# A change to a kernel

A Trainium2 kernel in raw Bass. Each change is traced through the code before it is run; then its result is given, and at the end why.

## The inputs

From the reference program:

~~~python
kernel_name = 'mk_prb_d2_jaxref_r4_8b3d3a'
~~~

The reference program's inputs, by name, type and shape:

~~~text
L0_attn_x: float32 [8, 1024, 256]
L0_attn_Wq: float32 [256, 256]
L0_attn_Wk: float32 [256, 256]
L0_attn_Wv: float32 [256, 256]
L0_attn_Wo: float32 [256, 256]
L0_ffn_W_gate: float32 [256, 8]
L0_ffn_b_gate: float32 [8]
L0_ffn_W1: float32 [8, 256, 256]
L0_ffn_b1: float32 [8, 256]
L0_ffn_W2: float32 [8, 256, 256]
L0_ffn_b2: float32 [8, 256]
L1_attn_Wq: float32 [256, 256]
L1_attn_Wk: float32 [256, 256]
L1_attn_Wv: float32 [256, 256]
L1_attn_Wo: float32 [256, 256]
L1_attn_bo: float32 [256]
L1_ffn_We: float32 [8, 256, 256]
L1_ffn_be: float32 [8, 256]
L1_ffn_Wg: float32 [256, 8]
L1_ffn_bg: float32 [8]
~~~

## The kernel

This version passes the check below. Parts that the changes do not touch are left out, as marked.

~~~python
from contextlib import ExitStack
import concourse.bass as bass
from concourse import mybir
F32 = mybir.dt.float32
BF16 = mybir.dt.bfloat16
ALU = mybir.AluOpType
ACT = mybir.ActivationFunctionType
AX_X = mybir.AxisListType.X
P = 128
BANK = 512
NB, T, D = 8, 1024, 256
H, DH = 16, 16
E = 8
GR = 16
EPS = 1e-5
TINY = 1e-12
LOWEST = -3.0e38
LAYERS = 2
NT = T // P
KD = D // P
GH = 4
NG = H // GH
HS = 32
VW = DH + 1
VROW = H * VW + HS - VW
CH = T // BANK
STACK = 6 * DH
Q_PARTS = (0, 0, 0, 1, 1, 2)
K_PARTS = (0, 1, 2, 0, 1, 0)
MROWS = 2
SROWS = STACK + MROWS
HT = NT // CH
NSETS = CH * NG
UNITS = [(n, k) for n in range(NSETS) for k in range((n // NG + 1) * HT)]
NU = len(UNITS)
FIRST = [next(u for u in range(NU) if UNITS[u][0] == n) for n in range(NSETS)]
LAST = [max(u for u in range(NU) if UNITS[u][0] == n) for n in range(NSETS)]
DRAIN = 4
def pieces_of(n):
    c = n % NSETS // NG
    return [(j, t, a, min(a + BANK, (t + 1) * P)) for a in range(0, (c + 1) * BANK, BANK)
            for j in range(GH) for t in range(c * HT, (c + 1) * HT)]
NPIECES = ([4] * 8 + [0] * 2 + [6, 6, 6, 7, 7] + [5] * 6 + [2] + [5] * 4 + [4] * 3 + [4] * 8 + [0]
           + [4] * 4 + [0] + [4] * 4 + [0])
STREAM = [(n, k) for n in range(2, NSETS + 2) for k in range(len(pieces_of(n)))]
assert len(NPIECES) == NU and sum(NPIECES) == len(STREAM)
BEFORE_TURN = 3
TURNS = {}
# ... lines 49 to 51 left out
QUANTA = CH * E * KD
LAG = 3
NHALVES = 2 * QUANTA + LAG
CHUNK_HALVES = QUANTA + LAG
X_FULL = 25
def spread(first, last, count, light):
    n = [1 if s in light else 0 for s in range(first, last + 1)]
    rest, free = count - sum(n), [k for k, a in enumerate(n) if a == 0]
    for m, k in enumerate(free):
        n[k] = (m + 1) * rest // len(free) - m * rest // len(free)
    return n
HALVES = ([0] * 3 + spread(3, X_FULL, CHUNK_HALVES, (3, 4, 5, 6, 7, 8, 9))
          + spread(X_FULL + 1, NU + 2, NHALVES - CHUNK_HALVES, (30, 31, 32, 33, 45)))
assert len(HALVES) == NU + 3 and sum(HALVES) == NHALVES and max(HALVES) <= 2
OT0, Y0 = LAST[NG - 1] + 3, X_FULL + 2
LN0, XT0, PROJ0, V0 = Y0 + 1, Y0 + 2, (30, 31, 32, 33), (45, 45, 46, 47)
GATES, GATE_ROWS = (0, 12), (2, 14)
GATE_PARTS, GATE_PACE = 13, 2
LN1, XT1, PROJ1, V1 = 4, 5, (6, 6, 7, 7), (8, 9, 10, 11)
OT1, Y1 = LAST[NSETS - 1] + 3, LAST[NSETS - 1] + 4
WB_FIRST = (3, 18)
NP = 2 * KD
def now(l, s):
    return [(0, NU + s), (1, s)] if l == 1 and s < DRAIN else [(l, s)]
def unit(l, s):
    return s if l >= 0 and 0 <= s < NU else None
def bundle(l, s):
    if not 0 <= s < NU:
        return []
    a = sum(NPIECES[:s])
    return [(n, k) for n, k in STREAM[a:a + NPIECES[s]] if l >= 0 or n >= NSETS]
def turned(l, s):
    n = TURNS.get(s)
    return n if n is not None and (l >= 0 or n >= NSETS) else None
def halves(l, s):
    return [(r, sum(HALVES[:d]) + m) for r, d in now(l, s) if r >= 0 and 0 <= d < len(HALVES)
            for m in range(HALVES[d])]
def begun(l, s):
    return [(r, p // 2) for r, p in halves(l, s) if p % 2 == 1 and p < 2 * QUANTA]
def experts_done(l, s):
    return [(r, (p - LAG) // QUANTA) for r, p in halves(l, s) if p >= LAG and (p - LAG + 1) % QUANTA == 0]
def ends_set(s):
    return LAST.index(s) if s in LAST else None
def projections(l, s):
    return ([(1, n, l) for n, at_step in enumerate(PROJ1) if at_step == s and l >= 0]
            + [(0, n, l + 1) for n, at_step in enumerate(PROJ0) if at_step == s])
def value_tiles(l, s):
    return ([(HT + n, l) for n, at_step in enumerate(V1) if at_step == s and l >= 0]
            + [(n, l + 1) for n, at_step in enumerate(V0) if at_step == s])
def unit_cols(u):
    n, k = UNITS[u]
    c = n // NG
    a = max(c * BANK, k * P)
    return a, (c + 1) * BANK - a
def is_diag(u):
    n, k = UNITS[u]
    return k >= n // NG * HT
DIAG_NO = {u: n for n, u in enumerate(u for u in range(NU) if is_diag(u))}
NDIAG = len(DIAG_NO)
BEFORE = [(-1, s) for s in range(LN0, NU)]
BODY = [(l, s) for l in range(LAYERS) for s in range(NU + (DRAIN if l == LAYERS - 1 else 0))]
def uses():
    mx, st, begin = {}, {}, {}
    for part in (BEFORE, BODY):
# ... lines 116 to 149 left out
MX, ST, BEGIN = uses()
LOOP_MX, LOOP_ST = BEGIN[0]
NMX, NST = len(MX) - LOOP_MX, len(ST) - LOOP_ST
assert LOOP_MX % 2 == LOOP_ST % 2 == NMX % 2 == NST % 2 == 0
NY = 2 * CH
def attention_moe_kernel(nc, A, out):
    ctx = ExitStack()
    with ctx:
        def sb(name, shape, dt=F32):
            return ctx.enter_context(nc.sbuf_tensor(name, shape, dt))
        def sem(name):
            return ctx.enter_context(nc.semaphore(name))
# ... lines 162 to 173 left out
        parts = sb("parts", [P, KD, 2, 3, BANK], BF16)
        rest = sb("rest", [P, 2, BANK])
        k_first = sb("k_first", [P, NG, GH, BANK], BF16)
        k_second = sb("k_second", [P, 2, GH, BANK], BF16)
# ... lines 178 to 185 left out
        gateT = sb("gateT", [P, T])
        hid = sb("hid", [P, 2, BANK])
        hs = sb("hs", [P, 3, BANK])
        wb = sb("wb", [P, 4, BANK])
        mask = sb("mask", [P, BANK], BF16)
        junk = sb("junk", [P, 4])
        ident = sb("ident", [P, P])
        identb = sb("identb", [P, P], BF16)
# ... lines 194 to 197 left out
        half = sb("half", [P, NT])
        rmax = sb("rmax", [P, 2, GH * HT])
        rmax0 = sb("rmax0", [P, GH * HT])
        mrest = sb("mrest", [P, GH * HT])
        mparts = sb("mparts", [P, MROWS * GH * HT], BF16)
# ... lines 203 to 208 left out
        gate = sb("gate", [P, NT, GR])
        cgt = sb("cgt", [P, HT, E, E])
        cge = sb("cge", [P, HT, E, E])
        earlier = sb("earlier", [P, E, E])
        qk_dram = nc.dram_tensor("qk_parts", (CH, KD, 2, 3, P, BANK), BF16, kind="Internal").ap()
        gate_dram = nc.dram_tensor("gate_rows", (CH, E, BANK), F32, kind="Internal").ap()
        def bank(name):
            return ctx.enter_context(nc.psum_tensor(name, [P, BANK], F32))
# ... lines 217 to 220 left out
        py = [bank(f"py{n}") for n in range(2)]
        w_attn = [sem(f"w_attn{l}") for l in range(LAYERS)]
        w_moe = [sem(f"w_moe{l}") for l in range(LAYERS)]
        consts = sem("consts")
# ... lines 225 to 229 left out
        mx_read = sem("mx_read")
        st_full = sem("st_full")
        st_read = sem("st_read")
        parts_ready = sem("parts_ready")
        qk_stored = [sem(f"qk_stored{n}") for n in range(KD)]
# ... lines 235 to 240 left out
        gate_stored = [sem(f"gate_stored{c}") for c in range(CH)]
        wb_loaded = [sem(f"wb_loaded{n}") for n in range(4)]
        msplit_ready = sem("msplit_ready")
# ... lines 244 to 249 left out
        hs_ready = sem("hs_ready")
# ... lines 251 to 256 left out
        dve_done = sem("dve_done")
        pool_done = sem("pool_done")
        block = ctx.enter_context(nc.Block())
        def at(i, l, per_round, n):
            return i * (LAYERS * per_round) + (l * per_round + n)
        def apart(eng):
            eng.sem_inc(waits_passed, 1)
        def mx_no(i, *key):
            return i * NMX + MX[key]
        def st_no(i, *key):
            return i * NST + ST[key]
        def mx_done(i, *key):
            return mx_no(i, *key) + 3
        def st_done(i, *key):
            return st_no(i, *key) + 3
        def own_chain(eng, s, per_iter):
            count, before = [0], [0]
            def link(i, ins):
                count[0] += 1
                ins.then_inc(s, 1)
                eng.wait_ge(s, i * per_iter + (before[0] + count[0]))
                apart(eng)
            def enter_loop():
                before[0], count[0] = count[0], 0
            def leave_loop():
                assert count[0] == per_iter, (count, per_iter)
            return link, enter_loop, leave_loop
        @block.sync
        def _(sp):
            def load(dst, src, s):
                sp.dma_start(dst, src).then_inc(s, 16)
            def load_attention(l):
                load(wqk[l][:, 0], A["wk"][l].rearrange("(k p) n -> p k n", p=P), w_attn[l])
                load(wqk[l][:, 1], A["wq"][l].rearrange("(k p) n -> p k n", p=P), w_attn[l])
                load(wvg[l][:], A["wvg"][l].rearrange("(k p) n -> p k n", p=P), w_attn[l])
                load(wo[l][:], A["wo"][l].rearrange("(k p) n -> p k n", p=P), w_attn[l])
                load(wbias[l][:], A["wbias"][l], w_attn[l])
                load(bg[l][:], A["bg"][l].partition_broadcast(P), w_attn[l])
            def load_x(b, c):
                sp.dma_start(x[:, c * HT:(c + 1) * HT],
                             A["x"][b].rearrange("(c t p) d -> c p t d", p=P, c=CH)[c]).then_inc(x_loaded[c], 16)
            def store_result(i, c):
                sp.dma_start(out[i].rearrange("(c t p) d -> c p t d", p=P, c=CH)[c], result).then_inc(stored[c], 16)
            def store_parts(i, l, c):
                for tile in range(KD):
                    for q in range(2):
                        sp.wait_ge(parts_ready, at(i, l, CH * NP, 2 + c * NP + tile * 2 + q + 1))
                        apart(sp)
                        sp.dma_start(qk_dram[c, tile, q].rearrange("a p t -> p a t"),
                                     parts[:, tile, q]).then_inc(qk_stored[tile], 16)
            def load_stack(i, l, n, q, buf, s):
                c, g = n // NG, n % NG
                sp.wait_ge(qk_stored[g // 2], at(i, l, CH * 32, (c + 1) * 32))
                apart(sp)
                row = (g % 2) * GH * DH
                src = qk_dram[c, g // 2, q, :, row:row + GH * DH, :].rearrange("a (h d) t -> a d h t", d=DH)
                for m, a in enumerate((K_PARTS, Q_PARTS)[q]):
                    sp.dma_start(buf[m * DH:(m + 1) * DH], src[a]).then_inc(s, 16)
            def scores_done(i, l, n):
                sp.wait_ge(st_read, st_done(i, l, "unit", LAST[n], GH - 1))
                apart(sp)
            def load_q(i, l, n):
                load_stack(i, l, n, 1, qs[:, n % NG], q_loaded[n % NG])
            def load_k(i, l, n):
                if n < NG:
                    load_stack(i, l, n, 0, k_first[:, n], k_first_loaded[n])
                else:
                    load_stack(i, l, n, 0, k_second[:, n % 2], k_second_loaded[n % 2])
            def load_maxima(i, l, n):
                sp.wait_ge(mx_read, mx_done(i, l, "turn", n))
                apart(sp)
                for a in range(MROWS):
                    row = qs[STACK + a:STACK + a + 1, n % NG].rearrange("p h (n q) -> p (h n) q", q=P)
                    sp.dma_start(row, mT[a * GH * HT:(a + 1) * GH * HT, :]).then_inc(mrow_loaded, 16)
            def store_gates(i, l, c):
                sp.wait_ge(hs_ready, at(i, l, QUANTA, 2))
                apart(sp)
                sp.wait_ge(mx_read, mx_done(i, l, "gateT", c))
                apart(sp)
                sp.dma_start(gate_dram[c], gateT[0:E, c * BANK:(c + 1) * BANK]).then_inc(gate_stored[c], 16)
            def next_batch(i, c):
                sp.wait_ge(mx_read, mx_done(i, LAYERS - 1, "y", 2 * c + 1))
                apart(sp)
                load_x((i + 1) % NB, c)
                store_result(i, c)
            for c in range(CH):
                sp.sem_inc(stored[c], 1)
                load_x(0, c)
            load_attention(0)
            store_parts(0, 0, 0)
            for n in range(NG):
                load_q(0, 0, n)
                load_k(0, 0, n)
            for n in range(2):
                load_maxima(0, -1, NSETS + n)
            with sp.Fori(0, NB) as i:
                for l in range(LAYERS):
                    store_gates(i, l, 0)
                    load_maxima(i, l, 2)
                    store_parts(i, l, 1)
                    scores_done(i, l, 0)
                    load_q(i, l, 4)
                    load_k(i, l, 4)
                    scores_done(i, l, 1)
                    load_q(i, l, 5)
                    load_k(i, l, 5)
                    load_maxima(i, l, 3)
                    scores_done(i, l, 2)
                    load_q(i, l, 6)
                    store_gates(i, l, 1)
                    load_maxima(i, l, 4)
                    scores_done(i, l, 3)
                    load_q(i, l, 7)
                    load_maxima(i, l, 5)
                    scores_done(i, l, 4)
                    load_k(i, l, 6)
                    if l == LAYERS - 1:
                        next_batch(i, 0)
                    load_maxima(i, l, 6)
                    scores_done(i, l, 5)
                    load_k(i, l, 7)
                    store_parts(i, l + 1, 0)
                    for n in range(2):
                        load_q(i, l + 1, n)
                        load_k(i, l + 1, n)
                    load_maxima(i, l, 7)
                    scores_done(i, l, 6)
                    load_q(i, l + 1, 2)
                    load_k(i, l + 1, 2)
# ... lines 386 to 391 left out
            for c in range(CH):
                sp.wait_ge(stored[c], 1 + 16 * NB)
                sp.wait_ge(x_loaded[c], 16 * (NB + 1))
        @block.gpsimd
        def _(pool):
            link, enter_loop, leave_loop = own_chain(pool, pool_done, LAYERS * (CH + 3 * NSETS))
            def then(ins):
                link(0, ins)
            pool.memset(half[:], -0.5).then_inc(parts_ready, 2)
            pool.memset(mask[:], 0.0).then_inc(hs_ready, 2)
            for m in (ident, identb, v, gateT, gate):
                then(pool.memset(m[:], 0.0))
            then(pool.memset(earlier[:], 0.0))
            pool.wait_ge(hs_ready, 2)
            for m in (ident, identb):
                then(pool.affine_select(out=m[:], in_=m[:], compare_op=ALU.not_equal, fill=1.0, base=0,
                                        pattern=[[-1, P]], channel_multiplier=1))
            tri = mask[:, BANK - P:BANK]
            then(pool.affine_select(out=tri, in_=tri, compare_op=ALU.is_ge, fill=LOWEST, base=0,
                                    pattern=[[-1, P]], channel_multiplier=1))
            then(pool.affine_select(out=earlier[:], in_=earlier[:], compare_op=ALU.is_ge, fill=1.0, base=0,
                                    pattern=[[-1, E], [1, E]], channel_multiplier=0))
            ones = v[:, :, 0:H * VW].rearrange("p t (h d) -> p t h d", d=VW)[:, :, :, DH:VW]
            then(pool.memset(ones, 1.0))
            then(pool.memset(k_first[STACK:P], 1.0))
            then(pool.memset(k_second[STACK:P], 1.0))
            then(pool.memset(gate[:, :, E:E + 1], 1.0))
            pool.wait_ge(parts_ready, 2)
            pool.memset(mrest[:], 0.0).then_inc(consts, 1)
            def deviations(i, l, c):
                ts = slice(c * HT, (c + 1) * HT)
                pool.wait_ge(stat_ready, at(i, l, CH, c + 1))
                apart(pool)
                link(i, pool.tensor_scalar(rstd[:, ts], mv[:, ts, 1], EPS, None, ALU.add))
                pool.tensor_tensor(rstd[:, ts], rstd[:, ts], half[:, 0:HT], ALU.pow).then_inc(rstd_ready, 1)
            def split_maxima(i, l, n):
                pool.wait_ge(mx_read, mx_done(i, l, "max", n, len(pieces_of(n)) - 1))
                apart(pool)
                m = GH * HT
                link(i, pool.tensor_scalar(mrest[:], rmax[:, n % 2], -1.0, None, ALU.mult))
                link(i, pool.tensor_copy(mparts[:, 0:m], mrest[:]))
                link(i, pool.tensor_tensor(mrest[:], mrest[:], mparts[:, 0:m], ALU.subtract))
                pool.tensor_copy(mparts[:, m:2 * m], mrest[:]).then_inc(msplit_ready, 1)
            def spread_gates(i, l, n):
                c = n // E
                if n % E == 0:
                    pool.wait_ge(gate_stored[c], at(i, l, 16, 16))
                    apart(pool)
                last = 2 * (n - 4) + 2 if n >= 4 else 0
                pool.wait_ge(hs_ready, at(i, l, QUANTA, 2 + last))
                apart(pool)
                pool.dma_start(wb[:, n % 4], gate_dram[c, n % E].partition_broadcast(P)
                               ).then_inc(wb_loaded[n % 4], 16)
            def gate_rows(i, l, q):
                c, e, k = q // (E * KD), q // KD % E, q % KD
                n = c * E + e
                pool.wait_ge(wb_loaded[n % 4], at(i, l, 64, 16 * (n // 4 + 1)))
                pool.wait_ge(hs_used, at(i, l, QUANTA, q + 1))
                if l == 0:
                    pool.wait_ge(h_read, i * QUANTA + (q + 2))
                    src = hid[:, q % 2]
                else:
                    src = xnT[:, k, c * BANK:(c + 1) * BANK]
                pool.tensor_tensor(hs[:, (l * QUANTA + q) % 3], src, wb[:, n % 4], ALU.mult).then_inc(hs_ready, 1)
            spread_at = {}
            for l in range(LAYERS):
                for n in range(CH * E):
                    free = 0
                    if n >= 4:
                        free = next(s for s in range(NU) if (l, 2 * (n - 4) + 1) in begun(l, s))
                    spread_at.setdefault((l, max(free, WB_FIRST[n // E])), []).append(n)
            def step(i, l, s):
                if turned(l, s) is not None:
                    split_maxima(i, l, turned(l, s))
                if s == XT1 and l >= 0:
                    deviations(i, l, 1)
                if s == XT0:
                    deviations(i, l + 1, 0)
                for r, q in begun(l, s):
                    gate_rows(i, r, q)
                if unit(l, s) is not None and is_diag(s):
                    pool.wait_ge(st_read, st_done(i, l, "unit", s, GH - 1))
                    apart(pool)
                    tri = probs[:, s % 2, :, 0:P]
                    pool.affine_select(out=tri, in_=tri, compare_op=ALU.is_ge, fill=0.0, base=0,
                                       pattern=[[0, GH], [1, P]], channel_multiplier=-1).then_inc(masked, 1)
                for c, n, r in projections(l, s - 1):
                    pool.wait_ge(mid_ready, at(i, r, CH * NP, c * NP + n + 1))
                    pool.tensor_tensor(parts[:, n // 2, n % 2, 2], rest[:, n % 2], parts[:, n // 2, n % 2, 1],
                                       ALU.subtract).then_inc(parts_ready, 1)
                for n in spread_at.get((l, s), []):
                    spread_gates(i, l, n)
            for l, s in BEFORE:
                step(0, l, s)
            enter_loop()
            with pool.Fori(0, NB) as i:
# ... lines 488 to 491 left out
        def _(act):
            act.wait_ge(consts, 1)
            for col, (s, n) in enumerate(((st_read, 2), (h_read, 1), (o_read, 1))):
                act.activation(graw[:, 0, col:col + 1], half[:, 0:1], ACT.Exp).then_inc(s, n)
            load = lambda dst, src, s: act.dma_start(dst, src).then_inc(s, 16)
            for dst, src in ((w1, A["w1"]), (w2, A["w2"])):
                load(dst[:], src.rearrange("e (k p) n -> p e k n", p=P), w_moe[0])
# ... lines 499 to 506 left out
            def full(i, *key):
                act.wait_ge(st_full, st_no(i, *key) + 1)
                return pst[ST[key] % 2]
            def exponentials(i, l, s, j):
                w = unit_cols(s)[1]
                if j == 0:
                    act.wait_ge(probs_used, at(i, l, NU, s + 1))
                ps = full(i, l, "unit", s, j)
                act.activation(probs[:, s % 2, j, 0:w], ps[:, 0:w], ACT.Exp, scale=DH ** -0.5).then_inc(st_read, 1)
            def hidden(i, l, p):
                if l == 0 and p % 2 == 1 and p < 2 * QUANTA:
                    q = p // 2
                    act.wait_ge(h_full, i * QUANTA + (q + 1))
                    act.wait_ge(hs_ready, at(i, 0, QUANTA, q + 1))
                    act.wait_ge(w_moe[0], 48)
                    act.activation(hid[:, q % 2], ph[:], ACT.Relu,
                                   bias=b1[:, q // KD % E, q % KD:q % KD + 1]).then_inc(h_read, 1)
            def step(i, l, s):
                work = halves(l, s)
                for r, p in work[:1]:
                    hidden(i, r, p)
                if unit(l, s) is not None:
                    exponentials(i, l, s, 0)
                if l == 1 and s in GATES:
                    c = GATES.index(s)
                    act.wait_ge(logits_ready, i * CH + (c + 1))
                    act.activation(graw[:, c * HT:(c + 1) * HT], gs[:, c * HT:(c + 1) * HT],
                                   ACT.Exp).then_inc(gexp_ready, 1)
                for r, d in now(l, s):
                    n = ends_set(d - 1)
                    if r >= 0 and n is not None:
                        act.wait_ge(probs_used, at(i, r, NU, 2 + d))
                        act.activation(oraw[:], po[:], ACT.Copy).then_inc(o_read, 1)
                if unit(l, s) is not None:
                    exponentials(i, l, s, 1)
                for r, p in work[1:]:
                    hidden(i, r, p)
                if unit(l, s) is not None:
                    exponentials(i, l, s, 2)
                if unit(l, s) is not None:
                    exponentials(i, l, s, 3)
                for c, n, r in projections(l, s - 1):
                    act.wait_ge(mx_read, mx_done(i, l, "proj", c, n))
                    act.activation(parts[:, n // 2, n % 2, 1], rest[:, n % 2], ACT.Copy).then_inc(mid_ready, 1)
                for r, d in now(l, s):
                    for c, at_step in enumerate((OT0, OT1)):
                        if r >= 0 and d == at_step:
                            if (r, c) in ((0, 0), (1, 1)):
                                act.wait_ge(stored[1 - c], i * 16 + (1 + 16 * c))
                            for k in range(KD):
                                ps = full(i, r, "oT", c, k)
                                act.activation(attn[:, k], ps[:], ACT.Copy).then_inc(st_read, 1)
                    for c, at_step in enumerate((XT0, XT1)):
                        if d == at_step and (r >= 0 or c == 0):
                            for k in range(KD):
                                ps = full(i, r, "xT", c, k)
                                act.activation(xnT[:, k, c * BANK:(c + 1) * BANK], ps[:],
                                               ACT.Copy).then_inc(st_read, 1)
                    for c, n, r1 in projections(r, d):
                        if (r, c) != (-1, 0):
                            act.wait_ge(qk_stored[n // 2], at(i, r1, CH * 32, c * 32))
                        act.wait_ge(mx_full, mx_no(i, r, "proj", c, n) + 1)
                        act.activation(parts[:, n // 2, n % 2, 0], pmx[MX[r, "proj", c, n] % 2][:],
                                       ACT.Copy).then_inc(hi_ready, 1)
                    for t, _ in value_tiles(r, d):
                        ps = full(i, r, "v", t)
                        dst = v[:, t, 0:H * VW].rearrange("p (h d) -> p h d", d=VW)[:, :, 0:DH]
                        act.activation(dst, ps[:, 0:D].rearrange("p (h d) -> p h d", d=DH), ACT.Copy)
                        act.activation(graw[:, t], ps[:, D:D + E], ACT.Copy).then_inc(st_read, 1)
            for l, s in BEFORE:
                step(0, l, s)
            with act.Fori(0, NB) as i:
                for l, s in BODY:
                    step(i, l, s)
        @block.vector
        def _(dve):
            dve.wait_ge(consts, 1)
            for col, (s, n) in enumerate(((mx_read, 2), (y_read, 2))):
                dve.memset(junk[:, col:col + 1], 0.0).then_inc(s, n)
            link, enter_loop, leave_loop = own_chain(dve, dve_done, LAYERS * (CH + 5 * CH + 2 * NSETS) + 7 * CH)
            def full(i, *key):
                dve.wait_ge(mx_full, mx_no(i, *key) + 1)
                return pmx[MX[key] % 2]
            def statistics(i, c):
                for t in range(c * HT, (c + 1) * HT):
                    ins = dve.bn_stats(stats[:, t], x[:, t])
                link(i, ins)
                for t in range(c * HT, (c + 1) * HT):
                    ins = dve.bn_aggr(mv[:, t], stats[:, t])
                ins.then_inc(stat_ready, 1)
            def normalise(i, l, c):
                dve.wait_ge(rstd_ready, at(i, l, CH, c + 1))
                for t in range(c * HT, (c + 1) * HT):
                    dve.tensor_scalar(xn[:, t - c * HT], x[:, t], mv[:, t, 0:1], rstd[:, t:t + 1], ALU.subtract,
                                      ALU.mult).then_inc(xn_ready, 1)
            def maximum(i, l, n, k):
                j, t, a, b = pieces_of(n)[k]
# ... lines 604 to 619 left out
            def gates(i, l, c, part):
                ts = slice(c * HT, (c + 1) * HT)
                tile_e = lambda a: a[:, ts].unsqueeze(2).broadcast_to([P, HT, E])
                value, picked = gs[:, ts], gate[:, ts, 0:E]
                other = value.unsqueeze(2).broadcast_to([P, HT, E, E])
                own = value.unsqueeze(3).broadcast_to([P, HT, E, E])
                if part == 0:
                    if c == 0:
                        dve.wait_ge(st_read, i * NST + (BEGIN[l][1] + 2))
                    else:
                        dve.wait_ge(st_read, st_done(i, l, "v", NT - 1))
                    dve.wait_ge(w_attn[l], 96)
                    link(i, dve.tensor_tensor(value, graw[:, ts], bg[l][:].unsqueeze(1).broadcast_to([P, HT, E]),
                                              ALU.add))
                elif part == 1 and l == 1:
                    link(i, dve.tensor_reduce(gtot[:, ts], value, AX_X, ALU.max))
                elif part == 2 and l == 1:
                    dve.tensor_tensor(value, value, tile_e(gtot), ALU.subtract).then_inc(logits_ready, 1)
                elif part == 3 and l == 1:
                    dve.wait_ge(gexp_ready, i * CH + (c + 1))
                    link(i, dve.tensor_reduce(gtot[:, ts], graw[:, ts], AX_X, ALU.add))
                elif part == 4 and l == 1:
                    link(i, dve.reciprocal(ginv[:, ts], gtot[:, ts]))
                elif part == 5 and l == 1:
                    link(i, dve.tensor_tensor(value, graw[:, ts], tile_e(ginv), ALU.mult))
                elif part == 6:
                    dve.tensor_tensor(cgt[:], other, own, ALU.is_gt)
                elif part == 7:
                    link(i, dve.tensor_tensor(cge[:], other, own, ALU.is_ge))
                elif part == 8:
                    link(i, dve.tensor_tensor(cge[:], cge[:], earlier[:].unsqueeze(1).broadcast_to([P, HT, E, E]),
                                              ALU.mult))
                elif part == 9:
                    link(i, dve.tensor_tensor(cgt[:], cgt[:], cge[:], ALU.max))
                elif part == 10:
                    link(i, dve.tensor_reduce(rank[:, ts], cgt[:], AX_X, ALU.add))
                elif part == 11:
                    pick = dve.scalar_tensor_tensor(out=picked, in0=rank[:, ts], scalar=1.5, in1=value,
                                                    op0=ALU.is_lt, op1=ALU.mult)
                    if l == 1:
                        link(i, pick)
                        link(i, dve.tensor_reduce(gtot[:, ts], picked, AX_X, ALU.add))
                    else:
                        pick.then_inc(gate_ready, 1)
                elif part == 12 and l == 1:
                    link(i, dve.reciprocal(ginv[:, ts], gtot[:, ts]))
                    dve.tensor_tensor(picked, picked, tile_e(ginv), ALU.mult).then_inc(gate_ready, 1)
# ... lines 667 to 678 left out
            def add_attention(i, l, c):
# ... lines 680 to 682 left out
                for b in range(2 * c, 2 * c + 2):
# ... lines 684 to 686 left out
                    dve.tensor_tensor(dst.rearrange("p t d -> p (t d)"), ps[:],
                                      x[:, rows].rearrange("p t d -> p (t d)"), ALU.add).then_inc(mx_read, 1)
            def add_experts(i, l, c):
                dve.wait_ge(hs_used, at(i, l, QUANTA, 3 + (c + 1) * E * KD))
                for b in range(2):
                    t = c * HT + b * 2
                    dve.tensor_tensor(x[:, t:t + 2].rearrange("p t d -> p (t d)"), py[b][:],
                                      x[:, t:t + 2].rearrange("p t d -> p (t d)"), ALU.add).then_inc(y_read, 1)
            def turn_maxima(i, l, n):
                ps = full(i, l, "turn", n)
                if (l, n) != (-1, NSETS):
                    dve.wait_ge(mrow_loaded, at(i, l, NSETS * 32, 32 * n))
                dve.tensor_copy(mT[:], ps[:].bitcast(BF16)[0:MROWS * GH * HT, 0:P]).then_inc(mx_read, 1)
            def step(i, l, s):
                work = bundle(l, s)
                for m in range(max(len(work), 2 * BEFORE_TURN - 2)):
                    if m == BEFORE_TURN and turned(l, s) is not None:
                        turn_maxima(i, l, turned(l, s))
                    for n, k in work[m:m + 1]:
                        maximum(i, l, n, k)
                    if m == 1 and s == XT0:
                        normalise(i, l + 1, 0)
                    if m == 1 and s == XT1 and l >= 0:
                        normalise(i, l, 1)
                    for c, first in enumerate(GATES):
                        part = ((s - first) * 4 + m) * GATE_PACE
                        if l >= 0 and s >= first and m < 4:
                            for n in range(part, min(part + GATE_PACE, GATE_PARTS)):
                                gates(i, l, c, n)
                for r, c in experts_done(l, s):
                    add_experts(i, r, c)
                for r, d in now(l, s):
                    if r >= 0 and ends_set(d - 2) is not None:
                        attention_output(i, r, ends_set(d - 2))
                    for c, at_step in enumerate((Y0, Y1)):
                        if r >= 0 and d == at_step:
                            add_attention(i, r, c)
                    if r >= 0 and d in GATE_ROWS:
                        c = GATE_ROWS.index(d)
                        ps = full(i, r, "gateT", c)
                        dve.tensor_copy(gateT[0:GR, c * BANK:(c + 1) * BANK], ps[0:GR, :]).then_inc(mx_read, 1)
                    for c, n, r1 in projections(r, d):
                        p = c * NP + n
                        dve.wait_ge(hi_ready, at(i, r1, CH * NP, p + 1))
                        dve.wait_ge(parts_ready, at(i, r1, CH * NP, p + 1))
                        dve.tensor_tensor(rest[:, n % 2], pmx[MX[r, "proj", c, n] % 2][:],
                                          parts[:, n // 2, n % 2, 0], ALU.subtract).then_inc(mx_read, 1)
                if s == LN0:
                    if l == 0:
                        dve.wait_ge(mx_read, mx_done(i, l, "y", 1))
                    else:
                        dve.wait_ge(x_loaded[0], i * 16 + (16 if l < 0 else 32))
                    apart(dve)
                    statistics(i, 0)
                if s == LN1 and l >= 0:
                    if l == 0:
                        dve.wait_ge(x_loaded[1], i * 16 + 16)
                    else:
                        dve.wait_ge(mx_read, mx_done(i, 0, "y", 3))
                    apart(dve)
                    statistics(i, 1)
            for l, s in BEFORE:
                step(0, l, s)
            enter_loop()
            with dve.Fori(0, NB) as i:
                for l, s in BODY:
# ... lines 753 to 755 left out
        def _(pe):
            pe.wait_ge(consts, 1)
            for b, (s, n) in enumerate(((probs_used, 2), (hs_used, 3))):
                pe.transpose(py[b][:, 0:P], ident[:], ident[:]).then_inc(s, n)
            def mx(i, *key):
                pe.wait_ge(mx_read, mx_no(i, *key) + 1)
                return pmx[MX[key] % 2]
            def st(i, *key):
                pe.wait_ge(st_read, st_no(i, *key) + 1)
                return pst[ST[key] % 2]
# ... lines 766 to 840 left out
            def turn(i, ps, src, k):
                for t in range(HT):
                    mm = pe.transpose(ps[:, t * P:(t + 1) * P], src[:, t, k * P:(k + 1) * P], ident[:])
                mm.then_inc(st_full, 1)
            def turn_maxima(i, l, n):
                pe.wait_ge(msplit_ready, at(i, l, NSETS, n + 1))
                bk = mx(i, l, "turn", n)
                apart(pe)
                pe.transpose(bk[:].bitcast(BF16)[0:MROWS * GH * HT, 0:P], mparts[:], identb[:]).then_inc(mx_full, 1)
            def turn_set(i, l, n):
                pe.wait_ge(o_read, at(i, l, NSETS, 1 + n + 1))
                bk = mx(i, l, "out", n)
                for t in range(HT):
                    mm = pe.transpose(bk[:, t * P:(t + 1) * P], oraw[:, t * P:(t + 1) * P], ident[:])
                mm.then_inc(mx_full, 1)
            def turn_output(i, l, c):
                pe.wait_ge(mx_read, mx_done(i, l, "out", (c + 1) * NG - 1))
                for k in range(KD):
                    turn(i, st(i, l, "oT", c, k), otok, k)
# ... lines 860 to 872 left out
            def turn_gates(i, l, c):
                pe.wait_ge(gate_ready, at(i, l, CH, c + 1))
                ps = mx(i, l, "gateT", c)
                for t in range(HT):
                    mm = pe.transpose(ps[0:GR, t * P:(t + 1) * P], gate[:, HT * c + t], ident[:])
                mm.then_inc(mx_full, 1)
# ... lines 879 to 893 left out
            def step(i, l, s):
                one, two = halves(l, s)[:1], halves(l, s)[1:]
                maxima(i, l, s, 0)
                for r, p in one:
                    hidden(i, r, p)
                    if r == 1:
                        expert_out(i, r, p, 0)
                maxima(i, l, s, 1)
                scores(i, l, s, 0)
                maxima(i, l, s, 2)
                attend(i, l, s)
                if turned(l, s) is not None:
                    turn_maxima(i, l, turned(l, s))
                maxima(i, l, s, 3)
                scores(i, l, s, 1)
                for r, p in two:
                    hidden(i, r, p)
                    if r == 1:
                        expert_out(i, r, p, 0)
                maxima(i, l, s, 4)
                for r, p in one:
                    if r == 0:
                        expert_out(i, r, p, 0)
                scores(i, l, s, 2)
                for r, p in one:
                    expert_out(i, r, p, 1)
                maxima(i, l, s, 5)
                for r, p in two:
                    if r == 0:
                        expert_out(i, r, p, 0)
                scores(i, l, s, 3)
                for r, p in two:
                    expert_out(i, r, p, 1)
                maxima(i, l, s, 6)
                for r, d in now(l, s):
                    if r >= 0 and ends_set(d - 2) is not None:
                        turn_set(i, r, ends_set(d - 2))
                    for c, at_step in enumerate((OT0, OT1)):
                        if r >= 0 and d == at_step:
                            turn_output(i, r, c)
                    for c, at_step in enumerate((Y0, Y1)):
                        if r >= 0 and d == at_step:
                            project_output(i, r, c)
                    if r >= 0 and d in GATE_ROWS:
                        turn_gates(i, r, GATE_ROWS.index(d))
                    for c, at_step in enumerate((XT0, XT1)):
                        if d == at_step and (r >= 0 or c == 0):
                            pe.wait_ge(xn_ready, at(i, r + 1 - c, NT, (c + 1) * HT))
                            for k in range(KD):
                                turn(i, st(i, r, "xT", c, k), xn, k)
                    for c, n, r1 in projections(r, d):
                        project(i, r, c, n, r1)
                    for t, r1 in value_tiles(r, d):
                        values(i, r, t, r1)
# ... lines 948 to 952 left out
def kernel(**inputs):
# ... lines 954 to 957 left out
    def biases(expert_bias, out_bias):
        rows = np.zeros((P, D), expert_bias.dtype)
        rows[:E] = expert_bias
        if out_bias is not None:
            rows[E] = out_bias
        return rows
# ... lines 964 to 976 left out
    def declare(name, a):
        a = np.ascontiguousarray(a)
        arrays[f"in_{name}"] = a
        return nc.dram_tensor(f"in_{name}", a.shape, mybir.dt.from_np(a.dtype), kind="ExternalInput").ap()
# ... lines 981 to 984 left out
    out = nc.dram_tensor("out_0", (NB, T, D), F32, kind="ExternalOutput").ap()
# ... lines 986 to 989 left out
~~~

## The check

Each version is built for the chip and then run in the instruction-level simulator with its race detector on. The run must end, and the outputs must be finite and agree with the reference within bounds. A version can fail by a data race, a semaphore race, a deadlock, NaN or inf, wrong values, a read of memory that it has not written, or a refusal by the build. The simulator fills memory that was never written with NaN and refuses most reads of bytes that still belong to an earlier tile. The race detector takes semaphore waits and drains, with what follows from them, as order. Queue order serves between TensorE's matmuls and transposes, except in the row-tile case below; on another engine it does not order a compute instruction's write after an earlier compute instruction's read, whatever the distance. It also counts as data races, when nothing orders them, two engines on one PSUM bank and 32-partition quadrant, reads included; two matmuls from different row tiles of one tiling mode into one bank and quadrant; and two Pool instructions in which different Q7 cores both read or both write the same 16 partitions, the cores being counted from each operand's start partition. A wait on an engine's compute instruction covers its earlier compute instructions. Most reads of SBUF or PSUM bytes last written under another tensor's name are refused, padding included.

## Change 1, to the kernel above

~~~diff
--- before.py
+++ after.py
@@ -60,16 +60,16 @@
     for m, k in enumerate(free):
         n[k] = (m + 1) * rest // len(free) - m * rest // len(free)
     return n
-HALVES = ([0] * 3 + spread(3, X_FULL, CHUNK_HALVES, (3, 4, 5, 6, 7, 8, 9))
-          + spread(X_FULL + 1, NU + 2, NHALVES - CHUNK_HALVES, (30, 31, 32, 33, 45)))
+HALVES = ([0] * 4 + spread(4, X_FULL, CHUNK_HALVES, (4, 5, 6, 7, 8, 9))
+          + spread(X_FULL + 1, NU + 2, NHALVES - CHUNK_HALVES, (31, 32, 33, 34, 45)))
 assert len(HALVES) == NU + 3 and sum(HALVES) == NHALVES and max(HALVES) <= 2
 OT0, Y0 = LAST[NG - 1] + 3, X_FULL + 2
-LN0, XT0, PROJ0, V0 = Y0 + 1, Y0 + 2, (30, 31, 32, 33), (45, 45, 46, 47)
-GATES, GATE_ROWS = (0, 12), (2, 14)
-GATE_PARTS, GATE_PACE = 13, 2
+LN0, XT0, PROJ0, V0 = Y0 + 2, Y0 + 3, (31, 32, 33, 34), (45, 45, 46, 47)
+GATES, GATE_ROWS = (0, 16), (2, 20)
+GATE_PARTS, GATE_PACE = 13, (2, 1)
 LN1, XT1, PROJ1, V1 = 4, 5, (6, 6, 7, 7), (8, 9, 10, 11)
 OT1, Y1 = LAST[NSETS - 1] + 3, LAST[NSETS - 1] + 4
-WB_FIRST = (3, 18)
+WB_FIRST = (4, 21)
 NP = 2 * KD
 def now(l, s):
     return [(0, NU + s), (1, s)] if l == 1 and s < DRAIN else [(l, s)]
@@ -297,13 +297,12 @@
                              A["x"][b].rearrange("(c t p) d -> c p t d", p=P, c=CH)[c]).then_inc(x_loaded[c], 16)
             def store_result(i, c):
                 sp.dma_start(out[i].rearrange("(c t p) d -> c p t d", p=P, c=CH)[c], result).then_inc(stored[c], 16)
-            def store_parts(i, l, c):
-                for tile in range(KD):
-                    for q in range(2):
-                        sp.wait_ge(parts_ready, at(i, l, CH * NP, 2 + c * NP + tile * 2 + q + 1))
-                        apart(sp)
-                        sp.dma_start(qk_dram[c, tile, q].rearrange("a p t -> p a t"),
-                                     parts[:, tile, q]).then_inc(qk_stored[tile], 16)
+            def store_parts(i, l, c, tile):
+                for q in range(2):
+                    sp.wait_ge(parts_ready, at(i, l, CH * NP, 2 + c * NP + tile * 2 + q + 1))
+                    apart(sp)
+                    sp.dma_start(qk_dram[c, tile, q].rearrange("a p t -> p a t"),
+                                 parts[:, tile, q]).then_inc(qk_stored[tile], 16)
             def load_stack(i, l, n, q, buf, s):
                 c, g = n // NG, n % NG
                 sp.wait_ge(qk_stored[g // 2], at(i, l, CH * 32, (c + 1) * 32))
@@ -343,8 +342,9 @@
                 sp.sem_inc(stored[c], 1)
                 load_x(0, c)
             load_attention(0)
-            store_parts(0, 0, 0)
             for n in range(NG):
+                if n % 2 == 0:
+                    store_parts(0, 0, 0, n // 2)
                 load_q(0, 0, n)
                 load_k(0, 0, n)
             for n in range(2):
@@ -353,20 +353,21 @@
                 for l in range(LAYERS):
                     store_gates(i, l, 0)
                     load_maxima(i, l, 2)
-                    store_parts(i, l, 1)
+                    store_parts(i, l, 1, 0)
                     scores_done(i, l, 0)
                     load_q(i, l, 4)
                     load_k(i, l, 4)
+                    store_parts(i, l, 1, 1)
                     scores_done(i, l, 1)
                     load_q(i, l, 5)
                     load_k(i, l, 5)
                     load_maxima(i, l, 3)
                     scores_done(i, l, 2)
                     load_q(i, l, 6)
-                    store_gates(i, l, 1)
                     load_maxima(i, l, 4)
                     scores_done(i, l, 3)
                     load_q(i, l, 7)
+                    store_gates(i, l, 1)
                     load_maxima(i, l, 5)
                     scores_done(i, l, 4)
                     load_k(i, l, 6)
@@ -375,10 +376,11 @@
                     load_maxima(i, l, 6)
                     scores_done(i, l, 5)
                     load_k(i, l, 7)
-                    store_parts(i, l + 1, 0)
+                    store_parts(i, l + 1, 0, 0)
                     for n in range(2):
                         load_q(i, l + 1, n)
                         load_k(i, l + 1, n)
+                    store_parts(i, l + 1, 0, 1)
                     load_maxima(i, l, 7)
                     scores_done(i, l, 6)
                     load_q(i, l + 1, 2)
@@ -394,54 +396,15 @@
                 sp.wait_ge(x_loaded[c], 16 * (NB + 1))
         @block.gpsimd
         def _(pool):
-            link, enter_loop, leave_loop = own_chain(pool, pool_done, LAYERS * (CH + 3 * NSETS))
+            link, enter_loop, leave_loop = own_chain(pool, pool_done, LAYERS * CH)
             def then(ins):
                 link(0, ins)
-            pool.memset(half[:], -0.5).then_inc(parts_ready, 2)
-            pool.memset(mask[:], 0.0).then_inc(hs_ready, 2)
-            for m in (ident, identb, v, gateT, gate):
-                then(pool.memset(m[:], 0.0))
-            then(pool.memset(earlier[:], 0.0))
-            pool.wait_ge(hs_ready, 2)
-            for m in (ident, identb):
-                then(pool.affine_select(out=m[:], in_=m[:], compare_op=ALU.not_equal, fill=1.0, base=0,
-                                        pattern=[[-1, P]], channel_multiplier=1))
-            tri = mask[:, BANK - P:BANK]
-            then(pool.affine_select(out=tri, in_=tri, compare_op=ALU.is_ge, fill=LOWEST, base=0,
-                                    pattern=[[-1, P]], channel_multiplier=1))
-            then(pool.affine_select(out=earlier[:], in_=earlier[:], compare_op=ALU.is_ge, fill=1.0, base=0,
-                                    pattern=[[-1, E], [1, E]], channel_multiplier=0))
-            ones = v[:, :, 0:H * VW].rearrange("p t (h d) -> p t h d", d=VW)[:, :, :, DH:VW]
-            then(pool.memset(ones, 1.0))
-            then(pool.memset(k_first[STACK:P], 1.0))
-            then(pool.memset(k_second[STACK:P], 1.0))
-            then(pool.memset(gate[:, :, E:E + 1], 1.0))
-            pool.wait_ge(parts_ready, 2)
-            pool.memset(mrest[:], 0.0).then_inc(consts, 1)
             def deviations(i, l, c):
                 ts = slice(c * HT, (c + 1) * HT)
                 pool.wait_ge(stat_ready, at(i, l, CH, c + 1))
                 apart(pool)
                 link(i, pool.tensor_scalar(rstd[:, ts], mv[:, ts, 1], EPS, None, ALU.add))
                 pool.tensor_tensor(rstd[:, ts], rstd[:, ts], half[:, 0:HT], ALU.pow).then_inc(rstd_ready, 1)
-            def split_maxima(i, l, n):
-                pool.wait_ge(mx_read, mx_done(i, l, "max", n, len(pieces_of(n)) - 1))
-                apart(pool)
-                m = GH * HT
-                link(i, pool.tensor_scalar(mrest[:], rmax[:, n % 2], -1.0, None, ALU.mult))
-                link(i, pool.tensor_copy(mparts[:, 0:m], mrest[:]))
-                link(i, pool.tensor_tensor(mrest[:], mrest[:], mparts[:, 0:m], ALU.subtract))
-                pool.tensor_copy(mparts[:, m:2 * m], mrest[:]).then_inc(msplit_ready, 1)
-            def spread_gates(i, l, n):
-                c = n // E
-                if n % E == 0:
-                    pool.wait_ge(gate_stored[c], at(i, l, 16, 16))
-                    apart(pool)
-                last = 2 * (n - 4) + 2 if n >= 4 else 0
-                pool.wait_ge(hs_ready, at(i, l, QUANTA, 2 + last))
-                apart(pool)
-                pool.dma_start(wb[:, n % 4], gate_dram[c, n % E].partition_broadcast(P)
-                               ).then_inc(wb_loaded[n % 4], 16)
             def gate_rows(i, l, q):
                 c, e, k = q // (E * KD), q // KD % E, q % KD
                 n = c * E + e
@@ -453,16 +416,7 @@
                 else:
                     src = xnT[:, k, c * BANK:(c + 1) * BANK]
                 pool.tensor_tensor(hs[:, (l * QUANTA + q) % 3], src, wb[:, n % 4], ALU.mult).then_inc(hs_ready, 1)
-            spread_at = {}
-            for l in range(LAYERS):
-                for n in range(CH * E):
-                    free = 0
-                    if n >= 4:
-                        free = next(s for s in range(NU) if (l, 2 * (n - 4) + 1) in begun(l, s))
-                    spread_at.setdefault((l, max(free, WB_FIRST[n // E])), []).append(n)
             def step(i, l, s):
-                if turned(l, s) is not None:
-                    split_maxima(i, l, turned(l, s))
                 if s == XT1 and l >= 0:
                     deviations(i, l, 1)
                 if s == XT0:
@@ -479,9 +433,29 @@
                     pool.wait_ge(mid_ready, at(i, r, CH * NP, c * NP + n + 1))
                     pool.tensor_tensor(parts[:, n // 2, n % 2, 2], rest[:, n % 2], parts[:, n // 2, n % 2, 1],
                                        ALU.subtract).then_inc(parts_ready, 1)
-                for n in spread_at.get((l, s), []):
-                    spread_gates(i, l, n)
-            for l, s in BEFORE:
+            pool.memset(half[:], -0.5).then_inc(parts_ready, 2)
+            pool.memset(mask[:], 0.0).then_inc(hs_ready, 2)
+            for m in (ident, identb):
+                then(pool.memset(m[:], 0.0))
+            pool.wait_ge(parts_ready, 2)
+            then(pool.affine_select(out=ident[:], in_=ident[:], compare_op=ALU.not_equal, fill=1.0, base=0,
+                                    pattern=[[-1, P]], channel_multiplier=1))
+            pool.affine_select(out=identb[:], in_=identb[:], compare_op=ALU.not_equal, fill=1.0, base=0,
+                               pattern=[[-1, P]], channel_multiplier=1).then_inc(consts, 1)
+            for l, s in BEFORE[:XT0 - LN0 + 1]:
+                step(0, l, s)
+            for m in (v, gateT, gate, earlier):
+                then(pool.memset(m[:], 0.0))
+            pool.wait_ge(hs_ready, 2)
+            tri = mask[:, BANK - P:BANK]
+            then(pool.affine_select(out=tri, in_=tri, compare_op=ALU.is_ge, fill=LOWEST, base=0,
+                                    pattern=[[-1, P]], channel_multiplier=1))
+            then(pool.affine_select(out=earlier[:], in_=earlier[:], compare_op=ALU.is_ge, fill=1.0, base=0,
+                                    pattern=[[-1, E], [1, E]], channel_multiplier=0))
+            ones = v[:, :, 0:H * VW].rearrange("p t (h d) -> p t h d", d=VW)[:, :, :, DH:VW]
+            then(pool.memset(ones, 1.0))
+            pool.memset(gate[:, :, E:E + 1], 1.0).then_inc(consts, 1)
+            for l, s in BEFORE[XT0 - LN0 + 1:]:
                 step(0, l, s)
             enter_loop()
             with pool.Fori(0, NB) as i:
@@ -521,6 +495,22 @@
                     act.wait_ge(w_moe[0], 48)
                     act.activation(hid[:, q % 2], ph[:], ACT.Relu,
                                    bias=b1[:, q // KD % E, q % KD:q % KD + 1]).then_inc(h_read, 1)
+            def spread_gates(i, l, n):
+                c = n // E
+                if n % E == 0:
+                    act.wait_ge(gate_stored[c], at(i, l, 16, 16))
+                last = 2 * (n - 4) + 2 if n >= 4 else 0
+                act.wait_ge(hs_ready, at(i, l, QUANTA, 2 + last))
+                apart(act)
+                act.dma_start(wb[:, n % 4], gate_dram[c, n % E].partition_broadcast(P)
+                              ).then_inc(wb_loaded[n % 4], 16)
+            spread_at = {}
+            for l in range(LAYERS):
+                for n in range(CH * E):
+                    free = 0
+                    if n >= 4:
+                        free = next(s for s in range(NU) if (l, 2 * (n - 4) + 1) in begun(l, s))
+                    spread_at.setdefault((l, max(free, WB_FIRST[n // E]) + (n % E if n < 4 else 0) // 2), []).append(n)
             def step(i, l, s):
                 work = halves(l, s)
                 for r, p in work[:1]:
@@ -569,10 +559,14 @@
                         act.activation(parts[:, n // 2, n % 2, 0], pmx[MX[r, "proj", c, n] % 2][:],
                                        ACT.Copy).then_inc(hi_ready, 1)
                     for t, _ in value_tiles(r, d):
+                        if l < 0:
+                            act.wait_ge(consts, 2)
                         ps = full(i, r, "v", t)
                         dst = v[:, t, 0:H * VW].rearrange("p (h d) -> p h d", d=VW)[:, :, 0:DH]
                         act.activation(dst, ps[:, 0:D].rearrange("p (h d) -> p h d", d=DH), ACT.Copy)
                         act.activation(graw[:, t], ps[:, D:D + E], ACT.Copy).then_inc(st_read, 1)
+                for n in spread_at.get((l, s), []):
+                    spread_gates(i, l, n)
             for l, s in BEFORE:
                 step(0, l, s)
             with act.Fori(0, NB) as i:
@@ -580,10 +574,9 @@
                     step(i, l, s)
         @block.vector
         def _(dve):
-            dve.wait_ge(consts, 1)
             for col, (s, n) in enumerate(((mx_read, 2), (y_read, 2))):
                 dve.memset(junk[:, col:col + 1], 0.0).then_inc(s, n)
-            link, enter_loop, leave_loop = own_chain(dve, dve_done, LAYERS * (CH + 5 * CH + 2 * NSETS) + 7 * CH)
+            link, enter_loop, leave_loop = own_chain(dve, dve_done, LAYERS * (CH + 5 * CH + 5 * NSETS) + 7 * CH)
             def full(i, *key):
                 dve.wait_ge(mx_full, mx_no(i, *key) + 1)
                 return pmx[MX[key] % 2]
@@ -692,6 +685,14 @@
                     t = c * HT + b * 2
                     dve.tensor_tensor(x[:, t:t + 2].rearrange("p t d -> p (t d)"), py[b][:],
                                       x[:, t:t + 2].rearrange("p t d -> p (t d)"), ALU.add).then_inc(y_read, 1)
+            def split_maxima(i, l, n):
+                dve.wait_ge(mx_read, mx_done(i, l, "max", n, len(pieces_of(n)) - 1))
+                apart(dve)
+                m = GH * HT
+                link(i, dve.tensor_scalar(mrest[:], rmax[:, n % 2], -1.0, None, ALU.mult))
+                link(i, dve.tensor_copy(mparts[:, 0:m], mrest[:]))
+                link(i, dve.tensor_tensor(mrest[:], mrest[:], mparts[:, 0:m], ALU.subtract))
+                dve.tensor_copy(mparts[:, m:2 * m], mrest[:]).then_inc(msplit_ready, 1)
             def turn_maxima(i, l, n):
                 ps = full(i, l, "turn", n)
                 if (l, n) != (-1, NSETS):
@@ -699,6 +700,8 @@
                 dve.tensor_copy(mT[:], ps[:].bitcast(BF16)[0:MROWS * GH * HT, 0:P]).then_inc(mx_read, 1)
             def step(i, l, s):
                 work = bundle(l, s)
+                if turned(l, s) is not None:
+                    split_maxima(i, l, turned(l, s))
                 for m in range(max(len(work), 2 * BEFORE_TURN - 2)):
                     if m == BEFORE_TURN and turned(l, s) is not None:
                         turn_maxima(i, l, turned(l, s))
@@ -709,9 +712,9 @@
                     if m == 1 and s == XT1 and l >= 0:
                         normalise(i, l, 1)
                     for c, first in enumerate(GATES):
-                        part = ((s - first) * 4 + m) * GATE_PACE
+                        part = ((s - first) * 4 + m) * GATE_PACE[c]
                         if l >= 0 and s >= first and m < 4:
-                            for n in range(part, min(part + GATE_PACE, GATE_PARTS)):
+                            for n in range(part, min(part + GATE_PACE[c], GATE_PARTS)):
                                 gates(i, l, c, n)
                 for r, c in experts_done(l, s):
                     add_experts(i, r, c)
@@ -746,6 +749,10 @@
                     apart(dve)
                     statistics(i, 1)
             for l, s in BEFORE:
+                if s == XT0 + 1:
+                    dve.memset(k_first[STACK:P], 1.0)
+                    dve.memset(k_second[STACK:P], 1.0)
+                    dve.wait_ge(consts, 2)
                 step(0, l, s)
             enter_loop()
             with dve.Fori(0, NB) as i:
~~~

### Trace

1. The hunks, in order.
- Schedule constants: HALVES starts at step 4, LN0=29, XT0=30, PROJ0=31..34, GATES=(0,16), GATE_ROWS=(2,20), GATE_PACE=(2,1), WB_FIRST=(4,21).
- `store_parts` is split per tile (parts, qk_dram, qk_stored). The SP order changes, and `store_gates(i,l,1)` moves later.
- Pool: its chain shrinks to LAYERS*CH, its initialisation comes in two phases around BEFORE[:2], and split_maxima and spread_gates leave it.
- ACT: gains spread_gates (wb, gate_dram, gate_stored, hs_ready, wb_loaded) and a `consts` >= 2 wait.
- DVE: loses the `consts` wait and gains split_maxima (rmax, mrest, mparts, msplit_ready), a per-chunk pace, the k_first/k_second memsets and `wait_ge(consts, 2)`.

2. HALVES arithmetic. QUANTA=32, CHUNK_HALVES=35, NHALVES=67. Steps 4..25 are 22 steps: 6 light, and 29 halves over 16 free steps, so 1 or 2 each. Steps 26..50 are 25 steps: 5 light, and 27 over 20. The length is 4+22+25=51=NU+3 and the maximum is 2. Both asserts hold. Chunk 0 ends with p=34 at step 25, before Y0=27. BEFORE still contains 4 projections, the turns and maxima of sets 8 and 9, 2 xT and 4 v tiles, so nothing printed changes the parity. `uses` is left out.

3. SP order. The preamble runs tile 0, loads n=0,1, tile 1, loads n=2,3. `load_stack` waits on `qk_stored[g // 2]`, which is the tile just stored. In the body, loads 4 and 5 need tile 0 and load 6 needs tile 1; both are stored first. For the next layer, loads 0 and 1 need tile 0 and load 2 follows tile 1. Is qk_dram overwritten while still read? Chunk 0 tile 1 was read by sets 2 and 3, and scores_done(3) precedes its store. Chunk 1 is stored no earlier relative to its old readers than before. ACT's `qk_stored` wait at PROJ1 (step 6) needs stores that SP reaches after scores_done(5), step 31 of the layer before. No cycle.

4. Gates for chunk 1. Parts are (s-16)*4+m: part 2 at step 16 m=2, part 12 at step 19 m=0, gateT at step 20. ACT at step 16 waits for logits_ready after exponential 0. DVE reaches m=2 once PE issues piece 2, which follows scores 0 and precedes scores 1. Part 3 then waits for gexp_ready, which ACT gives. No cycle. Chunk 0 is unchanged. The link counts do not depend on pace.

5. Pool initialisation. `consts` reaches 1 at the identb select; ident is linked before it, and half is covered by `wait_ge(parts_ready, 2)`. PE needs ident and identb there, ACT needs half. `consts` reaches 2 at the last gate memset. Could the second increment meet a wait for 1? Links on later Pool instructions come between, and they cover the identb select. mask, earlier, v, gateT and gate are all linked, or are the incrementing instruction. mask's first memset has `wait_ge(hs_ready, 2)` before the select.

6. Who reads phase-two data? ACT waits for 2 before writing v. DVE waits for 2 before step 31. PE waits only for 1, but PE's mx_read waits by step 38 cover DVE's step-31 rest subtraction, hence `consts` 2. Startup cycle? Pool needs stat_ready from DVE step 29, and DVE blocks only at step 31, after normalise in step 30, which needs Pool's step 30. It closes.

7. k_first[96:128] and k_second[96:128] are memset on DVE without an increment. Start partition 96 with 32 partitions is a quadrant. The loads write rows 0..95 only. The maxima rows are loaded after SP waits for a later DVE mx_read, and PE's maxima also wait on later mx_read values, so the memsets are covered.

8. split_maxima on DVE. Does DVE wait for its own later work? The wait is mx_done of the last piece of n, and the split stands before every piece of step s. Set ends from NPIECES: n=2 at step 3, 3 at 7, 4 at 14, 5 at 21, 6 at 28, 7 at 36, 8 at 41, 9 at 46. The TURNS lines (49 to 51) are left out. In the old code turn_maxima at m=3 precedes the piece at m=3, so a turn in the set's ending step would have hung wherever that step has 4 or more pieces. Those turns must come later, and the zeros at 37, 42 and 47 fit the following step. Only set 5, ending in step 21 with 2 pieces, could be turned in its own step under an unusual formula; that stays unseen.

9. Its hazards. rmax: RAW is covered by the mx_read wait; WAR against set n+2 by the first link. mrest: three linked steps; the last copy's read is followed by msplit_ready, PE's turn, and DVE's mx_full wait before the next split. mparts: the next write follows that same mx_full, so PE's read is over. The mrest memset was only the carrier of `consts`; mrest is now written before it is read. Operands are SBUF and all start at partition 0.

10. Chain counts. Pool keeps one link per deviations call, LAYERS*CH=4. DVE goes from 2*NSETS to 5*NSETS, three links for each of 8 turns per layer. Links before the loop go into `before`. The assert in leave_loop agrees.

11. spread_gates on ACT. n=0,1 go at step 4 and n=2,3 at step 5; gate_rows q=0 comes with p=1 at step 5, q=2 with p=5 at step 9. n=4 goes at step 7 after hs_ready 2+2, that is q=1 (p=3, step 7). Does Pool's q=1 need ACT beyond that point? It needs h_read from the start of ACT's step 7, hs_used from older quanta and wb[0], all earlier. Middle trip: n=8 needs q=9 (p=19, step 17), so it goes at 21; n=10 at 22, n=11 at 24; q=16 (p=33) is at step 25. Last: n=15 needs q=23 (p=47), inside the layer. gate_stored[1] comes from gateT at step 20, and SP gets there after scores_done(3) and turn 15.

12. Waits that left Pool. wb WAR: ACT waits for hs_ready, posted by the reading multiply. wb RAW: Pool still waits for wb_loaded, at full multiples of 16 with one load of a slot in flight, as the Trainium skill's DMA page asks. gate_dram is rewritten only after SP's hs_ready wait. rstd WAR is covered by stat_ready. Pool's xnT reads in layer 1 lie behind mask waits on st_read (steps up to 47 for chunk 0, step 8 on for chunk 1). The third part of parts is covered by mid_ready from ACT.

13. XT0=30 with xnT: PE's hidden reads of chunk 0 end by step 25, and ACT's copy waits for a later transpose. PROJ0 ends at 34, before the maxima of set 8 at 38.

14. Weighing. No fault follows from the printed lines. The riskiest new access is DVE's split writing mparts over PE's transpose input, closed by `ps = full(i, l, "turn", n)` of the turn before. What remains is the hidden TURNS rule for set 5, a possible hang. The forecast is a pass.

Verdict before the run: it passes the check (chance of passing: 83 in 100).

### Result

The version passed the check.

## Why change 1 passed

A near version deadlocked:

~~~text
DeadlockException: Deadlock detected!
simulate(): machine quiescent with 8 timeline(s) still parked — deadlock:
  Core 0: PE waits for SP, SP waits for DVE, DVE waits for PE.
  The program has branches, so an instruction said to be still to come may never run.
  Core 0: PE is stuck at I-8714 (RegisterAlu, just before kernel.py:783): mrow_loaded (Sem137) is 128 and must be >= 160. SP I-168 (DMACopy, kernel.py:329) adds 16 on each pass of its loop, and SP is stuck in that loop at I-261; 31 more instructions would add to it.
[cut]
~~~

From that version to this one:

~~~diff
--- before.py
+++ after.py
@@ -365,8 +365,8 @@
                     scores_done(i, l, 2)
                     load_q(i, l, 6)
-                    store_gates(i, l, 1)
                     load_maxima(i, l, 4)
                     scores_done(i, l, 3)
                     load_q(i, l, 7)
+                    store_gates(i, l, 1)
                     load_maxima(i, l, 5)
                     scores_done(i, l, 4)
~~~

The easiest place to break was SP's order around `store_gates(i, l, 1)`. That call waits for `mx_done(i, l, "gateT", c)`, and the change moves chunk 1's gate rows from step 14 to step 20 (`GATE_ROWS = (2, 20)`). Sets 0 to 3 have 4 units each and sets 4 to 7 have 8, so set 4 begins at step 16 and set 5 at step 24. SP must therefore issue `load_maxima(i, l, 4)` before it waits for step 20's work, and may issue `load_maxima(i, l, 5)` after it. The printed order does this.

The near version puts `store_gates(i, l, 1)` ahead of `load_maxima(i, l, 4)`. Each `load_maxima` adds 32 to `mrow_loaded`: two in the preamble plus sets 2 and 3 give the 128 of the message. The missing 160 is set 4's load. PE likely stands at set 4's scores in step 16 (that wait is left out), DVE waits for PE, and SP waits for DVE's gateT copy of step 20, which closes the cycle. In the old kernel the same order was safe because step 14 comes before step 16.

The deciding rule comes from the code: a queue runs its waits in order, so a wait for step 20 must not precede a load needed at step 16.

On a chip. No chip run of this version is shown, and a pass in the simulator leaves that open.

The trace in hindsight. The forecast was right. Step 11 came nearest to the deciding place: it places gateT at step 20 and SP's store after `scores_done(3)` and set 4's turn. It does not set that store against set 4's first step, 16, or set 5's, 24, so the deadlock risk is closed only in part; step 14 names `mparts` as riskiest instead. Recounts agree: 51 entries in HALVES, set 5's last piece in step 21, n=8 spread at 21, Pool links 4. Steps 8 and 11 rest on the left-out TURNS lines, and steps 7 and 9 partly on `scores`, `maxima` and `maximum`. The pass settles step 8's doubt: a split of set 5 in step 21 would have waited on a DVE read still to come.

To carry over. When a change moves a producer to a later step, find every queue that waits for it and check that each load placed behind that wait is first needed only after the new step. Here gateT at 20 must fall behind the load for step 16 and may precede the one for step 24.
